# A change to a kernel

A Trainium2 kernel in Tile for eight cores. Each change is traced through the code before it is run; then its result is given, and at the end why.

## The inputs

From the reference program:

~~~python
kernel_name = 'mk_macaron_d1_jaxref_r8_138754'
~~~

The reference program's inputs, by name, type and shape, before any split over the cores:

~~~text
L0_attn_x: bfloat16 [2, 1024, 128]
L0_attn_Wq: bfloat16 [128, 128]
L0_attn_bq: bfloat16 [128]
L0_attn_Wk: bfloat16 [128, 1024]
L0_attn_bk: bfloat16 [1024]
L0_attn_Wv: bfloat16 [128, 1024]
L0_attn_bv: bfloat16 [1024]
L0_attn_Wo: bfloat16 [1024, 128]
L0_attn_bo: bfloat16 [128]
L0_attn_Wc: bfloat16 [8, 64]
L0_ffn_group_centroids: bfloat16 [8, 128]
L0_ffn_expert_centroids: bfloat16 [32, 128]
L0_ffn_bias: bfloat16 [32]
L0_ffn_wg: bfloat16 [32, 128, 256]
L0_ffn_wu: bfloat16 [32, 128, 256]
L0_ffn_wd: bfloat16 [32, 256, 128]
L0_ffn_sg: bfloat16 [128, 256]
L0_ffn_su: bfloat16 [128, 256]
L0_ffn_sd: bfloat16 [256, 128]
~~~

## The kernel

This version passes the check below.

~~~python
import contextlib
import numpy as np
import concourse.bass as bass
from concourse import mybir
F32 = mybir.dt.float32
BF = mybir.dt.bfloat16
AF = mybir.ActivationFunctionType
OP = mybir.AluOpType
AX = mybir.AxisListType
R8 = ("core_a", "core_b", "hbm")
GROUPS = [list(range(8))]
E, G, H, D = 32, 8, 256, 128
CAP = 320
def input_shard_spec():
    return {
        "L0_attn_x": (None, R8, None),
        "L0_attn_Wq": (None, R8),
        "L0_attn_bq": (R8,),
        "L0_attn_Wk": (None, R8),
        "L0_attn_Wv": (None, R8),
    }
def kernel(tc, ins, outs):
    nc = tc.nc
    st = contextlib.ExitStack()
    with st:
        st.enter_context(tc.manual_schedule(engines={mybir.EngineType.PE, mybir.EngineType.DVE}))
        clock = [0.0]
        chains = []
        def spawn(gen, delay=0.0):
            chains.append([clock[0] + delay, gen])
        nested = [False]
        def tick(dt):
            clock[0] += dt
            if nested[0]:
                return
            nested[0] = True
            due = [c for c in chains if c[0] <= clock[0]]
            for c in due:
                with tc.high_priority():
                    lat = next(c[1], None)
                if lat is None:
                    chains.remove(c)
                else:
                    c[0] = clock[0] + lat
            nested[0] = False
        def drain(gen):
            if nested[0]:
                for _ in gen:
                    pass
                chains[:] = [c for c in chains if c[1] is not gen]
            while any(c[1] is gen for c in chains):
                tick(0.25)
        cst = st.enter_context(tc.sbuf_pool(name="cst", bufs=1))
        sb = st.enter_context(tc.sbuf_pool(name="sb", bufs=1))
        ps = st.enter_context(tc.psum_pool(name="ps", bufs=1))
        dram = st.enter_context(tc.tile_pool(name="dram", bufs=3, space=bass.MemoryType.DRAM))
        def psA(name, shape=(128, 512), dt=F32):
            return ps.tile(list(shape), dt, name=name, tag="A", bufs=6)
        def psX(name, shape, dt=F32):
            return ps.tile(list(shape), dt, name=name, tag="X", bufs=2)
        def after(dmas, mm):
            for d in dmas:
                tc.add_manual_dep(d.ins, mm.ins.name, mybir.DependencyInfo(
                    mybir.DependencyClass.Sync, mybir.DependencyReason.DATA), reason="pace the weight loads")
        x_bf = cst.tile([128, 2, D], BF, name="x_bf")
        cent_bf = cst.tile([G + E, D], BF, name="cent_bf")
        sgu = cst.tile([128, 2, H], BF, name="sgu")
        bias_bf = cst.tile([128, E], BF, name="bias_bf")
        nc.sync.dma_start(out=x_bf[:], in_=ins["L0_attn_x"].rearrange("b p d -> p b d"))
        nc.scalar.dma_start(out=cent_bf[0:G, :], in_=ins["L0_ffn_group_centroids"][:, :])
        nc.sync.dma_start(out=cent_bf[G:, :], in_=ins["L0_ffn_expert_centroids"][:, :])
        nc.scalar.dma_start(out=bias_bf[:], in_=ins["L0_ffn_bias"][:].unsqueeze(0).broadcast_to([128, E]))
        nc.sync.dma_start(out=sgu[:, 0, :], in_=ins["L0_ffn_sg"][:, :])
        nc.sync.dma_start(out=sgu[:, 1, :], in_=ins["L0_ffn_su"][:, :])
        wg = cst.tile([128, E, H], BF, name="wg")
        wu = cst.tile([128, E, H], BF, name="wu")
        wd = cst.tile([128, E, 2, D], BF, name="wd")
        sd = cst.tile([128, 2, D], BF, name="sd")
        warm = cst.tile([128, 512], BF, name="warm")
        nc.vector.memset(warm[:], 0.0)
        dum = cst.tile([128, 1], F32, name="dum")
        nc.vector.memset(dum[:], 0.0)
        nc.scalar.activation(out=dum[:], in_=dum[:], func=AF.Silu)
        pwm = psA("pwm")
        def warmup(n):
            for _ in range(n):
                nc.tensor.matmul(pwm[:], lhsT=warm[:, 0:128], rhs=warm[:], start=True, stop=True)
        def wload(c0, c1):
            a = nc.sync.dma_start(out=wg[:, c0:c1, :], in_=ins["L0_ffn_wg"][c0:c1].rearrange("e d h -> d e h"))
            b = nc.sync.dma_start(out=wu[:, c0:c1, :], in_=ins["L0_ffn_wu"][c0:c1].rearrange("e d h -> d e h"))
            return [a, b]
        def wdload(c0, c1):
            return [nc.sync.dma_start(
                out=wd[:, c0:c1, :, :], in_=ins["L0_ffn_wd"][c0:c1].rearrange("e (p j) d -> p e j d", j=2))]
        wload(0, 2)
        wload(2, 4)
        wload(4, 8)
        nc.sync.dma_start(out=sd[:], in_=ins["L0_ffn_sd"].rearrange("(p j) d -> p j d", j=2))
        wload(8, 12)
        wload(12, 16)
        wload(16, 20)
        tab = np.zeros((8, 8, 128), np.float32)
        for r in range(8):
            tab[r, :r, :] = 1.0
        tabd = nc.inline_tensor(tab)
        rmask = cst.tile([8, 128], F32, name="rmask")
        pid = nc.sync.partition_id()
        nc.sync.dma_start(out=rmask[:], in_=tabd[bass.ds(pid, 1), :, :].rearrange("o k m -> (o k) m"))
        idb = cst.tile([128, 128], BF, name="idb")
        idf = cst.tile([128, 128], F32, name="idf")
        for t in (idb, idf):
            nc.gpsimd.memset(t[:], 0.0)
            nc.gpsimd.affine_select(out=t[:], in_=t[:], compare_op=OP.not_equal, fill=1.0, base=0,
                                    pattern=[[-1, 128]], channel_multiplier=1)
        cpow = cst.tile([128, 2], F32, name="cpow")
        nc.vector.memset(cpow[:], -0.5)
        ones_bf = cst.tile([128, 128], BF, name="ones_bf")
        nc.vector.memset(ones_bf[:], 1.0)
        ones8 = cst.tile([8, 128], F32, name="ones8")
        nc.vector.memset(ones8[:], 1.0)
        tri = cst.tile([128, 128], BF, name="tri")
        x0 = sb.tile([128, 2, D], F32, name="x0")
        def ln_stats(xt, bs, nm):
            n = len(bs)
            s6 = sb.tile([128, n, 6], F32, name="s6" + nm)
            mv = sb.tile([128, n, 2], F32, name="mv" + nm)
            rstd = sb.tile([128, n], F32, name="rstd" + nm)
            ve = sb.tile([128, n], F32, name="ve" + nm)
            for k, b in enumerate(bs):
                nc.vector.bn_stats(out=s6[:, k, :], in_=xt[:, b, :])
            for k, b in enumerate(bs):
                nc.vector.bn_aggr(out=mv[:, k, :], in_=s6[:, k, :])
            nc.vector.tensor_scalar(out=ve[:], in0=mv[:, :, 1], scalar1=1e-5, scalar2=None, op0=OP.add)
            nc.gpsimd.tensor_tensor(out=rstd[:], in0=ve[:], in1=cpow[:, 0:n], op=OP.pow)
            return mv, rstd
        ch = cst.tile([128, G + E], BF, name="ch")
        cl = cst.tile([128, G + E], BF, name="cl")
        def centroids():
            n = G + E
            c6 = sb.tile([n, 6], F32, name="c6")
            cmv = sb.tile([n, 2], F32, name="cmv")
            cn = sb.tile([n, D], F32, name="cn")
            css = sb.tile([n, 1], F32, name="css")
            crn = sb.tile([n, 1], F32, name="crn")
            nc.vector.bn_stats(out=c6[:], in_=cent_bf[:])
            nc.vector.bn_aggr(out=cmv[:], in_=c6[:])
            nc.vector.scalar_tensor_tensor(out=css[:], in0=cmv[:, 0:1], scalar=cmv[:, 0:1], in1=cmv[:, 1:2], op0=OP.mult, op1=OP.add)
            nc.vector.tensor_scalar(out=css[:], in0=css[:], scalar1=float(D), scalar2=1e-24, op0=OP.mult, op1=OP.max)
            nc.gpsimd.tensor_tensor(out=crn[:], in0=css[:], in1=cpow[0:n, 0:1], op=OP.pow)
            yield
            nc.vector.tensor_scalar(out=cn[:], in0=cent_bf[:], scalar1=cmv[:, 0:1], scalar2=crn[:], op0=OP.subtract, op1=OP.mult)
            pc = psA("pc", [128, n])
            nc.tensor.transpose(pc[:], cn[:], idf[0:n, 0:n])
            nc.scalar.copy(out=ch[:], in_=pc[:])
            nc.vector.tensor_tensor(out=cl[:], in0=pc[:], in1=ch[:], op=OP.subtract)
        class Moe:
            def __init__(self, xt, bs, nm, n_early, n_pe, chunks, prior=None, src=None):
                self.n_pe, self.chunks = n_pe, chunks
                self.xt, self.bs, self.nm, self.n_early, self.prior = xt, bs, nm, n_early, prior
                self.src = xt if src is None else src
                self.n = len(bs)
                self.slow = 1.0
                self.ngated = 0
                self.W = 128 * self.n
                self.misc = psA
                self.acc = {}
                self.nacc = {b: 0 for b in bs}
            def stats(self):
                nm, n, W, xt = self.nm, self.n, self.W, self.src
                self.mv, self.rstd = ln_stats(xt, self.bs, nm)
                if xt is x_bf:
                    pr = psA("pr" + nm, [128, n, 128], BF)
                    for k, b in enumerate(self.bs):
                        nc.tensor.transpose(pr[:, k, :], xt[:, b, :], idb[:])
                    self.sT = [sb.tile([128, W], BF, name="xr" + nm)]
                    nc.scalar.copy(out=self.sT[0][:], in_=pr[:].rearrange("p k t -> p (k t)"))
            def normed(self):
                nm, n, W, xt, mv, rstd = self.nm, self.n, self.W, self.src, self.mv, self.rstd
                raw = xt is x_bf
                dt = BF if raw else F32
                xh = sb.tile([128, n, D], dt, name="xh" + nm)
                for k, b in enumerate(self.bs):
                    nc.vector.tensor_scalar(out=xh[:, k, :], in0=xt[:, b, :], scalar1=mv[:, k, 0:1],
                                            scalar2=rstd[:, k:k + 1], op0=OP.subtract, op1=OP.mult)
                self.xh = xh
            def turned(self):
                nm, n, W, xh = self.nm, self.n, self.W, self.xh
                raw = self.src is x_bf
                dt = BF if raw else F32
                ident = idb if raw else idf
                self.xT = sb.tile([128, W], BF, name="xT" + nm)
                pT = psA("pT" + nm, [128, n, 128], dt)
                for k in range(n):
                    nc.tensor.transpose(pT[:, k, :], xh[:, k, :], ident[:])
                pTf = pT[:].rearrange("p k t -> p (k t)")
                nc.scalar.copy(out=self.xT[:], in_=pTf)
                if not raw:
                    xTl = sb.tile([128, W], BF, name="xTl" + nm)
                    nc.vector.tensor_tensor(out=xTl[:], in0=pTf, in1=self.xT[:], op=OP.subtract)
                    self.sT = [self.xT, xTl]
            def inverse(self):
                nm, n, mv, rstd = self.nm, self.n, self.mv, self.rstd
                raw = self.src is x_bf
                n2 = sb.tile([128, n], F32, name="n2" + nm)
                self.inv = sb.tile([128, n], F32, name="inv" + nm)
                nc.vector.tensor_tensor(out=n2[:], in0=rstd[:], in1=rstd[:], op=OP.mult)
                nc.vector.scalar_tensor_tensor(out=n2[:], in0=n2[:], scalar=float(D), in1=mv[:, :, 1], op0=OP.mult, op1=OP.mult)
                nc.vector.tensor_scalar(out=n2[:], in0=n2[:], scalar1=1e-24, scalar2=None, op0=OP.max)
                nc.gpsimd.tensor_tensor(out=self.inv[:], in0=n2[:], in1=cpow[:, 0:n], op=OP.pow)
                if raw:
                    nc.gpsimd.tensor_tensor(out=self.inv[:], in0=self.inv[:], in1=rstd[:], op=OP.mult)
            def scores(self):
                nm, n = self.nm, self.n
                psc = self.misc("psc" + nm, [128, n, G + E])
                for k in range(n):
                    pairs = [(self.sT[0], ch), (self.sT[0], cl)] + [(t, ch) for t in self.sT[1:]]
                    for q, (t, c) in enumerate(pairs):
                        nc.tensor.matmul(psc[:, k, :], lhsT=t[:, k * 128:(k + 1) * 128], rhs=c[:],
                                         start=(q == 0), stop=(q == len(pairs) - 1))
                self.psc = psc
            def select(self):
                nm, n, sc = self.nm, self.n, self.psc
                t8 = sb.tile([128, n, 8], F32, name="t8" + nm)
                pen = sb.tile([128, n, G], F32, name="pen" + nm)
                bp = sb.tile([128, n, E], F32, name="bp" + nm)
                mk = sb.tile([128, n, E], F32, name="mk" + nm)
                e8 = sb.tile([128, n, 8], F32, name="e8" + nm)
                msk = sb.tile([128, n, E], BF, name="msk" + nm)
                self.msk = msk
                for k in range(n):
                    nc.vector.max(out=t8[:, k, :], in_=sc[:, k, 0:G])
                for k in range(n):
                    nc.vector.tensor_scalar(out=pen[:, k, :], in0=sc[:, k, 0:G], scalar1=t8[:, k, 3:4], scalar2=-1e9,
                                            op0=OP.is_lt, op1=OP.mult)
                for k in range(n):
                    nc.vector.tensor_tensor(
                        out=bp[:, k, :].rearrange("p (g q) -> p g q", q=4),
                        in0=bias_bf[:].rearrange("p (g q) -> p g q", q=4),
                        in1=pen[:, k, :].unsqueeze(2).broadcast_to([128, G, 4]), op=OP.add)
                for k in range(n):
                    nc.vector.scalar_tensor_tensor(out=mk[:, k, :], in0=sc[:, k, G:], scalar=self.inv[:, k:k + 1],
                                                   in1=bp[:, k, :], op0=OP.mult, op1=OP.add)
                for k in range(n):
                    nc.vector.max(out=e8[:, k, :], in_=mk[:, k, :])
                for k in range(n):
                    nc.vector.tensor_scalar(out=msk[:, k, :], in0=mk[:, k, :], scalar1=e8[:, k, 3:4], scalar2=None, op0=OP.is_ge)
                self.mk, self.e8 = mk, e8
            def count(self):
                nm, n, msk, mk, e8 = self.nm, self.n, self.msk, self.mk, self.e8
                pct = self.misc("pct" + nm, [1, n * E])
                mm = nc.tensor.matmul(pct[:], lhsT=ones_bf[:, 0:1], rhs=msk[:].rearrange("p k e -> p (k e)"), start=True, stop=True)
                if self is A:
                    after(wdload(12, 16) + wdload(0, 4), mm)
                cnt = sb.tile([1, n * E], F32, name="cnt" + nm)
                self.cnts = sb.tile([8, n * E], F32, name="cnts" + nm)
                nc.vector.tensor_copy(out=cnt[:], in_=pct[:])
                with tc.collective(replica_groups=GROUPS, shared_outs=[self.cnts[:]], sems=1) as cc:
                    (recv,) = cc.sems
                    inc = cc.remote_dma_broadcast_einops(self.cnts[:], cnt[:], remote_sem=recv, repeat="R p f -> S (R p) f")
                    cc.wait_inc(recv, inc, acquire=[self.cnts[:]])
                nb = sb.tile([128, n], F32, name="nb" + nm)
                nc.gpsimd.tensor_scalar(out=nb[:], in0=e8[:, :, 0], scalar1=-0.5, scalar2=None, op0=OP.mult)
                th = sb.tile([128, n, E], F32, name="th" + nm)
                for k in range(n):
                    nc.scalar.activation(out=th[:, k, :], in_=mk[:, k, :], func=AF.Tanh, scale=0.5, bias=nb[:, k:k + 1])
                om = sb.tile([128, n, E], F32, name="om" + nm)
                self.exs = sb.tile([128, n, E], F32, name="exs" + nm)
                nc.gpsimd.tensor_scalar(out=om[:], in0=th[:], scalar1=-1.0, scalar2=1.0, op0=OP.mult, op1=OP.add)
                nc.gpsimd.tensor_scalar(out=th[:], in0=th[:], scalar1=1.0, scalar2=None, op0=OP.add)
                yield 1.4
                nc.vector.reciprocal(out=om[:], in_=om[:])
                nc.gpsimd.tensor_tensor(out=th[:], in0=th[:], in1=om[:], op=OP.mult)
                nc.gpsimd.tensor_tensor(out=self.exs[:], in0=th[:], in1=msk[:], op=OP.mult)
                yield 1.0
                self.den = sb.tile([128, n], F32, name="den" + nm)
                nc.vector.tensor_reduce(out=self.den[:], in_=self.exs[:], axis=AX.X, op=OP.add)
                nc.vector.reciprocal(out=self.den[:], in_=self.den[:])
            def position(self):
                nm, n, W = self.nm, self.n, self.W
                pos = self.misc("pos" + nm, [128, n, E])
                for k, b in enumerate(self.bs):
                    mms = [(tri[:], self.msk[:, k, :]), (rmask[:], self.cnts[:, k * E:(k + 1) * E])]
                    if b == 1:
                        first = self.cnts[:, 0:E] if n == 2 else self.prior.cnts[:, 0:E]
                        mms.append((ones8[:], first))
                    for q, (l, r) in enumerate(mms):
                        self.pos_mm = nc.tensor.matmul(pos[:, k, :], lhsT=l, rhs=r, start=(q == 0), stop=(q == len(mms) - 1))
                self.pos = pos
                if self is A:
                    after(wdload(16, 20) + wdload(4, 8) + wdload(8, 12), self.pos_mm)
            def weigh(self):
                nm, n, pos = self.nm, self.n, self.pos
                fl = lambda t: t[:].rearrange("p k e -> p (k e)")
                den = self.den
                gk = sb.tile([128, n, E], F32, name="gk" + nm)
                gate = sb.tile([128, n, E], BF, name="gate" + nm)
                nc.vector.scalar_tensor_tensor(out=fl(gk), in0=fl(pos), scalar=float(CAP), in1=fl(self.exs), op0=OP.is_lt, op1=OP.mult)
                nc.vector.tensor_tensor(out=gate[:], in0=gk[:], in1=den[:].unsqueeze(2).broadcast_to([128, n, E]), op=OP.mult)
                self.gate = gate
            def gates(self):
                nm, n, W, gate = self.nm, self.n, self.W, self.gate
                e0, nk = self.n_early, self.n_pe
                self.gb = sb.tile([128, E, W], BF, name="gb" + nm, tag="gb%d" % n, bufs=3 - n)
                per = 512 // W
                for e in range(e0, e0 + nk, per):
                    pg = psA("pgb", [128, per, W])
                    for k in range(per):
                        for t in range(n):
                            nc.tensor.matmul(pg[:, k, t * 128:(t + 1) * 128],
                                             lhsT=gate[:, t, e + k:e + k + 1].broadcast_to([128, 128]), rhs=idb[:], start=True, stop=True)
                    nc.scalar.copy(out=self.gb[:, e:e + per, :], in_=pg[:])
                pgt = self.misc("pgt" + nm, [E, n, 128], BF)
                for k in range(n):
                    nc.tensor.transpose(pgt[:, k, :], gate[:, k, :], idb[:])
                gT = sb.tile([E, W], BF, name="gT" + nm)
                nc.vector.tensor_copy(out=gT[:], in_=pgt[:].rearrange("e k t -> e (k t)"))
                gd = dram.tile([E, W], BF, name="gd" + nm)
                nc.sync.dma_start(out=gd[:], in_=gT[:])
                reads = []
                for c, step in self.chunks:
                    reads.append(nc.sync.dma_start(out=self.gb[:, c:c + step, :],
                                      in_=gd[c:c + step, :].unsqueeze(0).broadcast_to([128, step, W])))
                if self is A:
                    after(wload(22, 24) + wdload(20, 24) + wload(24, 28) + wdload(24, 28)
                          + wload(28, 32) + wdload(28, 32), reads[0])
            def up(self, es, c0, c1, evac_u=False):
                w = c1 - c0
                m = len(es)
                N = m * 2 * w
                pgt = psA("pg")
                put = psA("pu")
                pg = pgt[:, 0:N].rearrange("p (e j t) -> p e j t", e=m, j=2)
                pu = put[:, 0:N].rearrange("p (e j t) -> p e j t", e=m, j=2)
                gated = es[0] is not None and es[0] >= self.n_early
                xg = None
                if gated:
                    xg = sb.tile([128, m, w], BF, name="xg", bufs=6)
                    e0 = es[0]
                    eng = nc.vector if self.ngated < 2 else nc.gpsimd
                    self.ngated += 1
                    eng.tensor_tensor(out=xg[:], in0=self.xT[:, c0:c1].unsqueeze(1).broadcast_to([128, m, w]),
                                            in1=self.gb[:, e0:e0 + m, c0:c1], op=OP.mult)
                for k, e in enumerate(es):
                    wv_ = (sgu[:, 0, :] if e is None else wg[:, e, :]).rearrange("p (q j) -> p j q", j=2)
                    for j in range(2):
                        nc.tensor.matmul(pg[:, k, j, :], lhsT=wv_[:, j, :], rhs=self.xT[:, c0:c1], start=True, stop=True)
                for k, e in enumerate(es):
                    wv_ = (sgu[:, 1, :] if e is None else wu[:, e, :]).rearrange("p (q j) -> p j q", j=2)
                    for j in range(2):
                        self.last = nc.tensor.matmul(pu[:, k, j, :], lhsT=wv_[:, j, :],
                                                     rhs=(xg[:, k, :] if gated else self.xT[:, c0:c1]), start=True, stop=True)
                def post():
                    s = sb.tile([128, 512], BF, name="s", bufs=4)
                    nc.scalar.activation(out=s[:, 0:N], in_=pgt[:, 0:N], func=AF.Silu)
                    if es[0] is None or gated:
                        h = sb.tile([128, 512], BF, name="h", bufs=6)
                    else:
                        h = sb.tile([128, 512], BF, name="hraw", bufs=20)
                    uin = put
                    if evac_u:
                        uin = sb.tile([128, 512], BF, name="u", bufs=4)
                        nc.scalar.copy(out=uin[:, 0:N], in_=put[:, 0:N])
                    nc.vector.tensor_tensor(out=h[:, 0:N], in0=s[:, 0:N], in1=uin[:, 0:N], op=OP.mult)
                    return h[:, 0:N].rearrange("p (e j t) -> p e j t", e=m, j=2)
                return post
            def gate_h(self, es, h, c0, c1):
                w = c1 - c0
                m = len(es)
                if True:
                    hg = sb.tile([128, m, 2, w], BF, name="hg", bufs=4)
                    for k, e in enumerate(es):
                        nc.vector.tensor_tensor(out=hg[:, k], in0=h[:, k],
                                                in1=self.gb[:, e, c0:c1].unsqueeze(1).broadcast_to([128, 2, w]), op=OP.mult)
                    return hg
            def down(self, es, h, c0, c1):
                w = c1 - c0
                for k, e in enumerate(es):
                    for j in range(2):
                        wj = sd[:, j, :] if e is None else wd[:, e, j, :]
                        for t in range(w // 128):
                            b = self.bs[c0 // 128 + t]
                            if b not in self.acc:
                                self.acc[b] = psX("acc" + self.nm, [128, 128])
                            n = self.nacc[b]
                            mm = nc.tensor.matmul(self.acc[b][:], lhsT=h[:, k, j, t * 128:(t + 1) * 128], rhs=wj,
                                             start=(n == 0), stop=(n == 2 * (E + 1) - 1))
                            self.nacc[b] += 1
                            self.last = mm
            def finish(self, b, xo):
                nc.vector.scalar_tensor_tensor(out=xo, in0=self.acc[b][:], scalar=0.5, in1=self.xt[:, b, :], op0=OP.mult, op1=OP.add)
            def chain(self):
                slow = self.slow
                self.stats()
                yield 1.1 * slow
                self.normed()
                yield 0.25 * slow
                self.turned()
                self.inverse()
                yield 0.6 * slow
                yield from self.routing()
            def routing(self):
                self.scores()
                yield 0.2
                self.select()
                yield 1.6 * self.slow
                yield from self.count()
                yield 1.2 * self.slow
                self.position()
                yield 0.25
                self.weigh()
                yield 0.4
                self.gates()
        x1 = sb.tile([128, 2, D], F32, name="x1")
        NA = 12
        NJ = 20
        A = Moe(x0, [0, 1], "a", n_early=NA, n_pe=8, chunks=[(0, 4), (4, 8), (20, 4), (24, 8)], src=x_bf)
        class Stream:
            def __init__(self):
                self.wait, self.acts, self.nu = [], [], 0
            def act(self, lag):
                while len(self.wait) > lag:
                    M, es, post, c0, c1, keep = self.wait.pop(0)
                    h = post()
                    if keep is not None:
                        keep(es, h)
                    else:
                        self.acts.append((M, es, h, c0, c1))
            def downs(self, lag):
                while len(self.acts) > lag:
                    M, es, h, c0, c1 = self.acts.pop(0)
                    M.down(es, h, c0, c1)
                    for b in M.bs:
                        if M.nacc.get(b) == 2 * (E + 1):
                            del M.nacc[b]
                            M.done(b)
                    tick(0.26 if len(es) * (c1 - c0) > 128 else 0.13)
            def unit(self, M, es, c0, c1, keep=None, dt=0.53):
                self.nu += 1
                post = M.up(es, c0, c1, evac_u=(self.nu % 2 == 0))
                self.wait.append((M, es, post, c0, c1, keep))
                tick(dt)
                self.act(1)
            def early(self, M, lst, n, c0, c1):
                for _ in range(min(n, len(lst))):
                    es, h = lst.pop(0)
                    self.acts.append((M, es, M.gate_h(es, h, c0, c1), c0, c1))
            def flush(self):
                self.act(0)
                yield 0.9
                while self.acts:
                    self.downs(len(self.acts) - 1)
                    yield 0.1
        warmup(18)
        A.stats()
        cen = centroids()
        next(cen)
        warmup(4)
        A.normed()
        A.turned()
        for _ in cen:
            pass
        A.inverse()
        nc.gpsimd.tensor_copy(out=x0[:], in_=x_bf[:])
        nc.gpsimd.affine_select(out=tri[:], in_=ones_bf[:], compare_op=OP.is_gt, fill=0.0, base=0,
                                pattern=[[1, 128]], channel_multiplier=-1)
        S = Stream()
        early = [[], []]
        def keep_a(es, h):
            for b in range(2):
                early[b].append((es, h[:, :, :, b * 128:(b + 1) * 128]))
        S.unit(A, [None], 0, 256)
        spawn(A.routing())
        tick(0)
        for e in range(NA):
            S.unit(A, [e], 0, 256, keep=keep_a, dt=0.7)
            if e == 7:
                after(wload(20, 22), A.last)
        while not hasattr(A, "gb"):
            tick(0.25)
        for e in range(NA, NJ):
            S.unit(A, [e], 0, 256)
            if e >= NA + 2:
                for b in range(2):
                    S.early(A, early[b], 1, b * 128, (b + 1) * 128)
            S.downs(4)
        wk = cst.tile([128, 128], BF, name="wk")
        wv = cst.tile([128, 128], BF, name="wv")
        wq = cst.tile([128, 16], BF, name="wq")
        bq = cst.tile([128, 2], BF, name="bq")
        wo = cst.tile([128, 8, D], BF, name="wo")
        bvT = cst.tile([128, 8], BF, name="bvT")
        bo = cst.tile([1, D], BF, name="bo")
        wcbd = cst.tile([128, 128], BF, name="wcbd")
        kw = cst.tile([128, 128], BF, name="kw")
        wqp = cst.tile([128, 2, 128], BF, name="wqp")
        bqp = cst.tile([128, 2], F32, name="bqp")
        kb = cst.tile([128, 1], F32, name="kb")
        bob = cst.tile([128, D], F32, name="bob")
        vsb = cst.tile([128, 16, 2, 65], BF, name="vsb")
        onef = cst.tile([1, 128], F32, name="onef")
        nc.gpsimd.memset(wcbd[:], 0.0)
        nc.gpsimd.memset(bq[:], 0.0)
        def attn_loads(mm):
            def ld(**kw):
                after([nc.sync.dma_start(**kw)], mm)
            with nc.allow_non_contiguous_dma(reason="small weights"):
                ld(out=wk[:], in_=ins["L0_attn_Wk"][:, :])
                ld(out=wv[:], in_=ins["L0_attn_Wv"][:, :])
                ld(out=wq[:], in_=ins["L0_attn_Wq"][:, :])
                ld(out=wo[:], in_=ins["L0_attn_Wo"].rearrange("(r k) d -> k r d", k=128))
                ld(out=bvT[:], in_=ins["L0_attn_bv"].rearrange("(r k) -> k r", k=128))
                ld(out=bo[:], in_=ins["L0_attn_bo"][:].unsqueeze(0))
                for h in range(2):
                    ld(out=wcbd[64 * h:64 * h + 64, 32 * h:32 * h + 8], in_=ins["L0_attn_Wc"].rearrange("d l -> l d"))
                    ld(out=bq[32 * h:32 * h + 8, h:h + 1], in_=ins["L0_attn_bq"][8 * h:8 * h + 8].unsqueeze(1))
        def attn_setup():
            nc.gpsimd.memset(wqp[:], 0.0)
            nc.gpsimd.memset(vsb[:, :, :, 64:65], 1.0)
            nc.gpsimd.memset(kb[:], 0.0)
            nc.gpsimd.memset(onef[:], 1.0)
            for h in range(2):
                nc.gpsimd.tensor_copy(out=wqp[:, h, 32 * h:32 * h + 8], in_=wq[:, 8 * h:8 * h + 8])
            nc.gpsimd.tensor_copy(out=bqp[:], in_=bq[:])
            pw = psA("pw", [128, 128], BF)
            nc.tensor.transpose(pw[:], wk[:], idb[:])
            wkT = sb.tile([128, 128], BF, name="wkT")
            nc.scalar.copy(out=wkT[:], in_=pw[:])
            yield 0.6
            pk = psA("pk", [128, 128])
            nc.tensor.matmul(pk[:], lhsT=wkT[:], rhs=wcbd[:], start=True, stop=True)
            nc.scalar.copy(out=kw[:], in_=pk[:])
            yield 0.3
            pb = psA("pb", [1, 128])
            for r in range(8):
                nc.tensor.matmul(pb[:], lhsT=bvT[:, r:r + 1], rhs=wo[:, r, :], start=(r == 0), stop=(r == 7))
            br = sb.tile([1, 128], F32, name="br")
            nc.vector.tensor_tensor(out=br[:], in0=pb[:], in1=bo[:], op=OP.add)
            yield 0.6
            pbb = psA("pbb", [128, 128])
            nc.tensor.matmul(pbb[:], lhsT=onef[:], rhs=br[:], start=True, stop=True)
            nc.scalar.copy(out=bob[:], in_=pbb[:])
        hT = [cst.tile([128, 128], BF, name=f"hT{b}") for b in range(2)]
        hA = [cst.tile([128, 8, 128], BF, name=f"hA{b}") for b in range(2)]
        x1b = sb.tile([128, 2, D], F32, name="x1b")
        def gather_h(b):
            A.finish(b, x1[:, b, :])
            mv, rstd = ln_stats(x1, [b], f"h{b}")
            yield 1.9
            xh = sb.tile([128, D], BF, name="xhb", bufs=2)
            nc.vector.tensor_scalar(out=xh[:], in0=x1[:, b, :], scalar1=mv[:, 0, 0:1],
                                    scalar2=rstd[:, 0:1], op0=OP.subtract, op1=OP.mult)
            yield 0.25
            pT = psA("pTb", [128, 128], BF)
            nc.tensor.transpose(pT[:], xh[:], idb[:])
            nc.vector.tensor_copy(out=hT[b][:], in_=pT[:])
            with tc.collective(replica_groups=GROUPS, shared_outs=[hA[b][:]], sems=1) as cc:
                (recv,) = cc.sems
                inc = cc.remote_dma_broadcast_einops(hA[b][:], hT[b][:], remote_sem=recv, repeat="R p f -> S p R f")
                cc.wait_inc(recv, inc, acquire=[hA[b][:]])
        gather = [gather_h(b) for b in range(2)]
        A.done = lambda b: spawn(gather[b])
        attn_loads(A.last)
        for b in range(2):
            c0, c1 = b * 128, (b + 1) * 128
            for e in range(NJ, E, 2):
                S.unit(A, [e, e + 1], c0, c1)
                S.early(A, early[b], 2 if e == NJ + 2 else 1, c0, c1)
                S.downs(3)
                if b == 1 and e == NJ + 4:
                    spawn(attn_setup())
            S.early(A, early[b], 99, c0, c1)
        qm = [cst.tile([128, 8, 2, 128], BF, name=f"qm{b}") for b in range(2)]
        kt = [cst.tile([128, 1024], BF, name=f"kt{b}") for b in range(2)]
        yT = [cst.tile([128, 1024], BF, name=f"yT{b}") for b in range(2)]
        yTr = [cst.tile([128, 8, 128], BF, name=f"yTr{b}") for b in range(2)]
        def proj(b, c):
            hf = hA[b][:].rearrange("p r t -> p (r t)")
            cs = slice(c * 512, (c + 1) * 512)
            for h in range(2):
                pq = psA("pq")
                nc.tensor.matmul(pq[:], lhsT=wqp[:, h, :], rhs=hf[:, cs], start=True, stop=True)
                qo = qm[b][:, c * 4:c * 4 + 4, h, :]
                qi = pq[:].rearrange("p (i t) -> p i t", i=4)
                if h == 0 and b == 0 and c == 0:
                    nc.scalar.activation(out=qo, in_=qi, func=AF.Identity, bias=bqp[:, h:h + 1])
                else:
                    nc.vector.tensor_scalar(out=qo, in0=qi, scalar1=bqp[:, h:h + 1], scalar2=None, op0=OP.add)
                yield 0.5
            pkk = psA("pkk")
            nc.tensor.matmul(pkk[:], lhsT=kw[:], rhs=hf[:, cs], start=True, stop=True)
            if b == 0 and c == 0:
                nc.scalar.activation(out=kt[b][:, cs], in_=pkk[:], func=AF.Identity, bias=kb[:])
            else:
                nc.vector.tensor_scalar(out=kt[b][:, cs], in0=pkk[:], scalar1=kb[:], scalar2=None, op0=OP.add)
            yield 0.5
            pv = psA("pv", [128, 4, 2, 64])
            for jj in range(4):
                j8 = c * 4 + jj
                nc.tensor.matmul(pv[:, jj, :, :].rearrange("p h l -> p (h l)"), lhsT=hf[:, j8 * 128:(j8 + 1) * 128],
                                 rhs=wv[:], start=True, stop=True)
            nc.vector.tensor_copy(out=vsb[:, b * 8 + c * 4:b * 8 + c * 4 + 4, :, 0:64], in_=pv[:])
        def attend(b, then, mids):
            blocks = [(i, j) for i in range(8) for j in range(i + 1)]
            where = {}
            todo = [0, 2, 4, 6]
            late = []
            def finish(i):
                while len(late) >= 2:
                    drain(late[0])
                if i == 2:
                    while fl in [c[1] for c in chains] or S.acts:
                        tick(0.1)
                    tick(0.1)
                pyx = psX("py", [128, 512])
                py = pyx[:, 0:260].rearrange("p (g c) -> p g c", g=4)
                for k in range(2):
                    for h in range(2):
                        for j in range(i + k + 1):
                            pt, q = where[i + k, j]
                            nc.tensor.matmul(py[:, 2 * k + h, :], lhsT=pt[:, q, h, :], rhs=vsb[:, b * 8 + j, h, :],
                                             start=(j == 0), stop=(j == i + k))
                rs = sb.tile([128, 4], F32, name="rs", bufs=3)
                nc.vector.reciprocal(out=rs[:], in_=py[:, :, 64])
                ys = sb.tile([128, 4, 64], BF, name="ys", bufs=3)
                nc.vector.tensor_tensor(out=ys[:], in0=py[:, :, 0:64], in1=rs[:].unsqueeze(2).broadcast_to([128, 4, 64]), op=OP.mult)
                def turn():
                    pyt = pyx[:, 264:392].bitcast(BF)
                    for k in range(2):
                        nc.tensor.transpose(pyt[:, k * 128:(k + 1) * 128], ys[:, 2 * k:2 * k + 2, :].rearrange("p h l -> p (h l)"), idb[:])
                    nc.vector.tensor_copy(out=yT[b][:, i * 128:(i + 2) * 128], in_=pyt)
                    late.pop(0)
                    if i == 6:
                        spawn(then)
                        yield 0
                    yield from ()
                late.append(turn())
                spawn(late[-1], 1.1)
                tick(0.18 * (i + 2))
            nch = len(blocks) // 2
            LAG = 4
            for c in range(nch + LAG):
                if c < nch:
                    blk = blocks[c * 2:(c + 1) * 2]
                    pS = psA("pS", [128, 2, 256])
                    pt = sb.tile([128, 2, 2, 128], BF, name="pt", bufs=16)
                    for q, (i, j) in enumerate(blk):
                        where[i, j] = (pt, q)
                        nc.tensor.matmul(pS[:, q, :], lhsT=kt[b][:, j * 128:(j + 1) * 128],
                                         rhs=qm[b][:, i, :, :].rearrange("p h t -> p (h t)"), start=True, stop=True)
                    nc.scalar.activation(out=pt[:].rearrange("p n h t -> p n (h t)"), in_=pS[:], func=AF.Exp, scale=0.125)
                    for q, (i, j) in enumerate(blk):
                        if i == j:
                            nc.gpsimd.affine_select(out=pt[:, q, :, :], in_=pt[:, q, :, :], compare_op=OP.is_ge, fill=0.0,
                                                    base=0, pattern=[[0, 2], [1, 128]], channel_multiplier=-1)
                    tick(0.27)
                if c in mids:
                    mids[c]()
                done = (c - LAG + 1) * 2
                while todo and (todo[0] + 2) * (todo[0] + 3) // 2 <= done:
                    finish(todo.pop(0))
        def exchange_y(b):
            with tc.collective(replica_groups=GROUPS, shared_outs=[yTr[b][:]], sems=1) as cc:
                (recv,) = cc.sems
                inc = cc.remote_dma_broadcast_einops(yTr[b][:], yT[b][:].rearrange("p (s f) -> p s f", s=8), remote_sem=recv,
                                                     rearrange="R p S f -> S p R f")
                cc.wait_inc(recv, inc, acquire=[yTr[b][:]])
        x2 = sb.tile([128, 2, D], F32, name="x2")
        def out_proj(b):
            pa = psA("pao", [128, 128])
            for r in range(8):
                nc.tensor.matmul(pa[:], lhsT=yTr[b][:, r, :], rhs=wo[:, r, :], start=(r == 0), stop=(r == 7))
            return pa
        x3 = sb.tile([128, 2, D], BF, name="x3")
        xall = [cst.tile([128, 8, 128], BF, name=f"xall{b}") for b in range(2)]
        NE = [16, 16]
        CH = [(24, 4), (0, 4), (28, 4), (4, 4), (8, 8)]
        C = [Moe(x2, [0], "c", n_early=NE[0], n_pe=8, chunks=CH)]
        C[0].slow = 1.2
        C.append(Moe(x2, [1], "d", n_early=NE[1], n_pe=8, chunks=CH, prior=C[0]))
        C[1].slow = 1.5
        def prep(b):
            exchange_y(b)
            nc.gpsimd.tensor_tensor(out=x1b[:, b, :], in0=x1[:, b, :], in1=bob[:], op=OP.add)
            yield 2.6
            pa = out_proj(b)
            yield 0.5
            nc.vector.tensor_tensor(out=x2[:, b, :], in0=pa[:], in1=x1b[:, b, :], op=OP.add)
            yield from C[b].chain()
        def second():
            yield from proj(0, 1)
            while gather[1] in [c[1] for c in chains] or S.acts:
                yield 0.5
            yield 2.6
            yield from proj(1, 0)
            yield from proj(1, 1)
        prep0, prep1 = prep(0), prep(1)
        drain(gather[0])
        fl = S.flush()
        spawn(fl)
        tick(0)
        nc.scalar.activation(out=dum[:], in_=dum[:], func=AF.Exp)
        for _ in proj(0, 0):
            pass
        sec = second()
        spawn(sec)
        attend(0, prep0, {})
        drain(sec)
        attend(1, prep1, {})
        def emit_out(b):
            with tc.collective(replica_groups=GROUPS, shared_outs=[xall[b][:]], sems=1) as cc:
                (recv,) = cc.sems
                inc = cc.remote_dma_broadcast_einops(xall[b][:], x3[:, b, :], remote_sem=recv, repeat="R p f -> S p R f")
                cc.wait_inc(recv, inc, acquire=[xall[b][:]])
            nc.sync.dma_start(out=outs[0][b].rearrange("(r p) d -> p r d", r=8), in_=xall[b][:])
        for M, b in ((C[0], 0), (C[1], 1)):
            M.done = lambda b, M=M: (M.finish(b, x3[:, b, :]), emit_out(b))
        nc_early = [[], []]
        for b in range(2):
            M = C[b]
            while not hasattr(M, "mk"):
                tick(0.25)
            lst = nc_early[b]
            keep = lambda es, h, lst=lst: lst.append((es, h))
            S.unit(M, [None], 0, 128)
            for e in range(0, M.n_early, 2):
                S.unit(M, [e, e + 1], 0, 128, keep=keep)
                S.downs(max(0, 2 - e // 2))
            while not hasattr(M, "gb"):
                tick(0.25)
            for e in range(M.n_early, E, 2):
                S.unit(M, [e, e + 1], 0, 128)
                if e >= M.n_early + 6:
                    S.early(M, lst, 1 if e < M.n_early + 10 else 2, 0, 128)
                S.downs(3)
            while lst:
                S.early(M, lst, 1, 0, 128)
                S.downs(3)
        for _ in S.flush():
            pass
~~~

## The check

Each version is built for the chip and then run in the instruction-level simulator with its race detector on. The run must end, and the outputs must be finite and agree with the reference within bounds. A version can fail by a data race, a semaphore race, a deadlock, NaN or inf, wrong values, a read of memory that it has not written, or a refusal by the build. The simulator fills memory that was never written with NaN and refuses most reads of bytes that still belong to an earlier tile. Tile gives a tile its slot at its first write; tiles of one tag take their slots in the order in which the code first writes them, while other ready work may be reordered; a deadlock over slots is found when the kernel is built.

## Change 1, to the kernel above

~~~diff
--- before.py
+++ after.py
@@ -498,6 +498,8 @@
         bob = cst.tile([128, D], F32, name="bob")
         vsb = cst.tile([128, 16, 2, 65], BF, name="vsb")
         onef = cst.tile([1, 128], F32, name="onef")
+        onec = cst.tile([128, 1], F32, name="onec")
+        nc.gpsimd.memset(onec[:], 1.0)
         nc.gpsimd.memset(wcbd[:], 0.0)
         nc.gpsimd.memset(bq[:], 0.0)
         def attn_loads(mm):
@@ -599,6 +601,53 @@
                 nc.tensor.matmul(pv[:, jj, :, :].rearrange("p h l -> p (h l)"), lhsT=hf[:, j8 * 128:(j8 + 1) * 128],
                                  rhs=wv[:], start=True, stop=True)
             nc.vector.tensor_copy(out=vsb[:, b * 8 + c * 4:b * 8 + c * 4 + 4, :, 0:64], in_=pv[:])
+        rsall = [cst.tile([128, 16], F32, name=f"rsall{b}") for b in range(2)]
+        def guard(b):
+            cl = sb.tile([128, 16], F32, name=f"cl{b}")
+            ok = sb.tile([128, 1], F32, name=f"ok{b}")
+            nok = sb.tile([1, 1], mybir.dt.int32, name=f"nok{b}")
+            nc.vector.tensor_scalar(out=cl[:], in0=rsall[b][:], scalar1=1e-30, scalar2=1e20, op0=OP.max, op1=OP.min)
+            nc.vector.scalar_tensor_tensor(out=cl[:], in0=cl[:], scalar=1.0, in1=rsall[b][:], op0=OP.mult, op1=OP.is_equal,
+                                           accum_out=ok[:])
+            yield 0.4
+            pn = psA("pn", [1, 1])
+            nc.tensor.matmul(pn[:], lhsT=ok[:], rhs=onec[:], start=True, stop=True)
+            nc.vector.tensor_copy(out=nok[:], in_=pn[:])
+            yield 0.4
+            rv = nc.values_load(nok[0:1, 0:1])
+            with tc.If(rv < 2048):
+                attend_max(b)
+        def attend_max(b):
+            for i in range(8):
+                n = (i + 1) * 128
+                ym = sb.tile([128, 2, 64], BF, name="ym")
+                for h in range(2):
+                    sS = sb.tile([128, 1024], F32, name="sS")
+                    for c in range(0, n, 512):
+                        w = min(512, n - c)
+                        pS = psA("pSm")
+                        nc.tensor.matmul(pS[:, 0:w], lhsT=qm[b][:, i, h, :], rhs=kt[b][:, c:c + w], start=True, stop=True)
+                        nc.vector.tensor_copy(out=sS[:, c:c + w], in_=pS[:, 0:w])
+                    nc.gpsimd.affine_select(out=sS[:, n - 128:n], in_=sS[:, n - 128:n], compare_op=OP.is_ge, fill=-3e38, base=0,
+                                            pattern=[[-1, 128]], channel_multiplier=1)
+                    mx = sb.tile([128, 1], F32, name="mx")
+                    sm = sb.tile([128, 1], F32, name="sm")
+                    nc.vector.tensor_reduce(out=mx[:], in_=sS[:, 0:n], axis=AX.X, op=OP.max)
+                    nc.vector.tensor_scalar(out=sS[:, 0:n], in0=sS[:, 0:n], scalar1=mx[:], scalar2=None, op0=OP.subtract)
+                    pm = sb.tile([128, 1024], BF, name="pm")
+                    nc.scalar.activation(out=pm[:, 0:n], in_=sS[:, 0:n], func=AF.Exp, scale=0.125)
+                    pym = psX("pym", [128, 65])
+                    for j in range(i + 1):
+                        pT = psA("pTm", [128, 128], BF)
+                        nc.tensor.transpose(pT[:], pm[:, j * 128:(j + 1) * 128], idb[:])
+                        ptm = sb.tile([128, 128], BF, name="ptm", bufs=2)
+                        nc.vector.tensor_copy(out=ptm[:], in_=pT[:])
+                        nc.tensor.matmul(pym[:], lhsT=ptm[:], rhs=vsb[:, b * 8 + j, h, :], start=(j == 0), stop=(j == i))
+                    nc.vector.reciprocal(out=sm[:], in_=pym[:, 64:65])
+                    nc.vector.tensor_scalar(out=ym[:, h, :], in0=pym[:, 0:64], scalar1=sm[:], scalar2=None, op0=OP.mult)
+                pyt = psX("pytm", [128, 128], BF)
+                nc.tensor.transpose(pyt[:], ym[:].rearrange("p h l -> p (h l)"), idb[:])
+                nc.vector.tensor_copy(out=yT[b][:, i * 128:(i + 1) * 128], in_=pyt[:])
         def attend(b, then, mids):
             blocks = [(i, j) for i in range(8) for j in range(i + 1)]
             where = {}
@@ -619,10 +668,10 @@
                             pt, q = where[i + k, j]
                             nc.tensor.matmul(py[:, 2 * k + h, :], lhsT=pt[:, q, h, :], rhs=vsb[:, b * 8 + j, h, :],
                                              start=(j == 0), stop=(j == i + k))
-                rs = sb.tile([128, 4], F32, name="rs", bufs=3)
-                nc.vector.reciprocal(out=rs[:], in_=py[:, :, 64])
+                rs = rsall[b][:, 2 * i:2 * i + 4]
+                nc.vector.reciprocal(out=rs, in_=py[:, :, 64])
                 ys = sb.tile([128, 4, 64], BF, name="ys", bufs=3)
-                nc.vector.tensor_tensor(out=ys[:], in0=py[:, :, 0:64], in1=rs[:].unsqueeze(2).broadcast_to([128, 4, 64]), op=OP.mult)
+                nc.vector.tensor_tensor(out=ys[:], in0=py[:, :, 0:64], in1=rs.unsqueeze(2).broadcast_to([128, 4, 64]), op=OP.mult)
                 def turn():
                     pyt = pyx[:, 264:392].bitcast(BF)
                     for k in range(2):
@@ -630,6 +679,7 @@
                     nc.vector.tensor_copy(out=yT[b][:, i * 128:(i + 2) * 128], in_=pyt)
                     late.pop(0)
                     if i == 6:
+                        yield from guard(b)
                         spawn(then)
                         yield 0
                     yield from ()
~~~

### Trace

1. Diff, in order.
   - `onec`: fp32 [128,1], memset on gpsimd.
   - `rsall[b]`: fp32 [128,16] in `cst`.
   - `guard(b)`: new SBUF tiles `cl`, `ok`, `nok`; PSUM `pn` (tag A); a register load; a `tc.If`.
   - `attend_max(b)`: `ym`, `sS`, `mx`, `sm`, `pm`, `ptm`; `pSm`, `pTm` in tag A; `pym`, `pytm` in tag X; overwrites `yT[b]`.
   - `finish`: `rs` becomes a slice of `rsall[b]`.
   - `turn` for i == 6: runs `guard(b)` before `spawn(then)`.

2. Coverage of `rsall`. The slice is `2 * i:2 * i + 4` for i = 0, 2, 4, 6, giving 0:4, 4:8, 8:12, 12:16. All 16 columns are written by `reciprocal` before the guard's first read, which follows `finish(6)` on DVE. Nothing unwritten is read.

3. The guard's arithmetic. Each row attends at least to itself, so denominators are positive sums of exponentials; with ordinary scores the reciprocal lies between 1e-30 and 1e20. The clamp returns the same value, `is_equal` gives 1, and summing 16 columns gives 16. The matmul `lhsT=ok[:], rhs=onec[:]` contracts 128 partitions: [1,1] = 2048, exact in fp32 and in int32. `rv < 2048` is false. Should the accumulator mean something else, the fallback would run, so its values matter too.

4. Fallback values. For i = 7, n = 1024: c = 0 and 512, each w = 512, one bank. For i = 0, n = 128, w = 128. For i = 4, n = 640: w = 512 then 128. `sS[:, 0:n]` is fully written before the reduce. The mask keeps p - t >= 0, key not after query, on the diagonal block. After the max is subtracted, the exponent keeps scale 0.125, and division by column 64 of `pym` restores the softmax. `ym` is [128, 2*64], its transpose lands in `yT[b]` columns i*128, the layout the fast path writes. The fallback gives the same answer.

5. Operand legality. Matmul and transpose outputs are in PSUM; bf16 inputs transpose into bf16 PSUM tiles; gpsimd touches only `sS` and `onec`, both SBUF, which respects the Trainium skill's PSUM page: GpSimd has no PSUM access. DVE instructions take at most one PSUM tensor. `pSm` is 2048 bytes, exactly a bank. `tc.If(rv < n)` is a documented form. Nothing here is illegal.

6. SBUF in bytes per partition.
   - `cst` before: weights 49152; early constants 5952; attention constants through `onef` 9184; `hT`..`xall` 29184. Sum 93472.
   - `sb` before: x0, x1, x1b, x2, x3 4608; gb 32768, pt 16384, hraw 20480, h 6144, s 4096, u 4096, hg 4096, xg 3072, sum 91136; layernorm 672; centroids 640; Moe a 4672; c and d 5312; wkT, br, xhb, ys 2816, plus the old rs 96. Without rs: 109856.
   - Added: sS 4096, pm 2048, ptm 512, ym 256, rsall 128, cl 128, ok and nok 128, onec 32, mx and sm 64: 7392.
   - Total 93472 + 109856 + 7392 = 210720, against about 208 KiB = 212992 in the skill's SBUF page. About 2.2 KiB remain at 32-byte rounding: it fits, narrowly.

7. X slots at guard(0). Question: can `pym` need a slot while both are held by `py` tiles whose `turn` comes later in PE order? `finish(6)` does `spawn(late[-1], 1.1)` and then ticks 1.44, so the turn runs inside that tick. Guard yields 0.4 twice. After `attend(0)` comes `drain(sec)`, ticking 0.25. `sec` has to wait out gather[1] (about 2.15), a poll of 0.5, 2.6, and six yields of 0.5: near 8 after flush. From `finish(2)` to the end is 0.72 + 9*0.27 + 1.08 + 1.44, near 5.7. About 2 remain, so the If is emitted inside the drain, before any `py` of `attend(1)`.
   Even if it slipped, the first `finish` of `attend(1)` comes only at c = 5 and holds one slot. A's accumulators are finished, since `second` waits for gather[1]. X is free.

8. X slots at guard(1). Turns 4 and 6 have run. C[0]'s accumulator may hold one slot. Inside the If `pym` for h = 0 is read by `reciprocal` and `tensor_scalar` before `pym` for h = 1 is written, then `pytm`, each consumed at once. One free slot suffices.

9. A slots at guard(1). `S.unit` calls `tick(dt)` before `self.act(1)`, so two units can be waiting: four tiles `pg`, `pu`. The prep0 chain can hold `psc` or `pos`: five. The sixth serves `pn`, `pSm`, `pTm`, each consumed by the next DVE copy. No instruction inside needs a later release, so no cycle forms.

10. Rotations inside the fallback. `sS` (one slot) for h = 1 waits on ACT's exp of h = 0, which needs only earlier DVE work and the free `pm`; `pm` waits on PE transposes already earlier in order. `ym` waits on the transpose into `pytm`. All edges point backward.

11. Control and ordering. PE waits for `nok`, which needs DVE's copy, which needs the `pn` matmul, earlier on PE: acyclic. No collective is inside the If, so a core-dependent branch removes no remote increment. `yT[b]` is read by `exchange_y`, spawned through `then` after the guard, so fast-path and fallback writes precede it; Tile tracks those accesses. In Python, `late.pop(0)` runs before the guard, so later `drain(late[0])` calls are unaffected, and the spawn still occurs once.

12. Forecast. No fault follows from the printed lines. The riskiest access is PSUM allocation inside the If beside open accumulators; consumption of each tile before the next closes it. Residual risk is the narrow SBUF margin and how the builder treats a conditional under manual scheduling, which the lines do not show. A pass is expected.

Verdict before the run: it passes the check (chance of passing: 58 in 100).

### Result

The version deadlocked.

~~~text
concourse.bass_interp.DeadlockException: Deadlock detected!
Tile pSm_2338 (needed by I-2335, BassTileConditionalBlock from kernel.py::618) is waiting for a slot of tag 'A' of pool 'ps' (bufs=6); only 1 of that tag's slots is held (by pu_2319), but this control-flow block can't start until as many are free as its body uses.
If the tiles on a line above must be live at the same time, raise bufs= for their tag or give some of them another tag.
Core 0, ins I-3013, InstTensorTensor from kernel.py::363 deadlocked waiting for instruction I-2335, BassTileConditionalBlock from kernel.py::618 to start in instruction I-3013
Core 0, ins I-3016, InstMatmult from kernel.py::346 deadlocked waiting for instruction I-2999, InstMatmult from kernel.py::642 to start in instruction I-3016
Core 0, ins I-3016, InstMatmult from kernel.py::346 deadlocked waiting for instruction I-2335, BassTileConditionalBlock from kernel.py::618 to start in instruction I-3016
Core 0, ins I-3017, InstMatmult from kernel.py::346 deadlocked waiting for instruction I-2999, InstMatmult from kernel.py::642 to start in instruction I-3017
Core 0, ins I-3017, InstMatmult from kernel.py::346 deadlocked waiting for instruction I-3016, InstMatmult from kernel.py::346 to start in instruction I-3017
Core 0, ins I-3018, InstMatmult from kernel.py::346 deadlocked waiting for instruction I-3017, InstMatmult from kernel.py::346 to start in instruction I-3018
Core 0, ins I-3019, InstMatmult from kernel.py::346 deadlocked waiting for instruction I-3017, In
~~~

## Trying a fix

Block I-2335, the `tc.If` at line 618, needs for `pSm_2338` as many tag A slots as its body uses. The loops of `attend_max` take more than six `pSm` and `pTm`, so likely all six, yet `pu_2319` holds one. Only units emitted after `attend(1)` leave a `pu` open there, so this is guard(1): `S.unit` ticks before `self.act(1)`. The reader of `pu` follows the block in DVE's manual order. `pym` and `pytm` ask tag X the same. The body must claim no PSUM slot: two banks first written before the If serve it. Two, because a transpose clears a bank's written bits and would break `pym`'s sum.

~~~diff
--- before.py
+++ after.py
@@ -611,12 +611,14 @@
                                            accum_out=ok[:])
             yield 0.4
-            pn = psA("pn", [1, 1])
-            nc.tensor.matmul(pn[:], lhsT=ok[:], rhs=onec[:], start=True, stop=True)
-            nc.vector.tensor_copy(out=nok[:], in_=pn[:])
+            pn = psA("pn")
+            nc.tensor.matmul(pn[0:1, 0:1], lhsT=ok[:], rhs=onec[:], start=True, stop=True)
+            nc.vector.tensor_copy(out=nok[:], in_=pn[0:1, 0:1])
             yield 0.4
+            pym = psA("pym")
+            nc.vector.memset(pym[:], 0.0)
             rv = nc.values_load(nok[0:1, 0:1])
             with tc.If(rv < 2048):
-                attend_max(b)
-        def attend_max(b):
+                attend_max(b, pn, pym)
+        def attend_max(b, pS, pym):
             for i in range(8):
                 n = (i + 1) * 128
@@ -626,5 +628,4 @@
                     for c in range(0, n, 512):
                         w = min(512, n - c)
-                        pS = psA("pSm")
                         nc.tensor.matmul(pS[:, 0:w], lhsT=qm[b][:, i, h, :], rhs=kt[b][:, c:c + w], start=True, stop=True)
                         nc.vector.tensor_copy(out=sS[:, c:c + w], in_=pS[:, 0:w])
@@ -637,16 +638,15 @@
                     pm = sb.tile([128, 1024], BF, name="pm")
                     nc.scalar.activation(out=pm[:, 0:n], in_=sS[:, 0:n], func=AF.Exp, scale=0.125)
-                    pym = psX("pym", [128, 65])
                     for j in range(i + 1):
-                        pT = psA("pTm", [128, 128], BF)
-                        nc.tensor.transpose(pT[:], pm[:, j * 128:(j + 1) * 128], idb[:])
+                        pT = pS[:, 0:64].bitcast(BF)
+                        nc.tensor.transpose(pT, pm[:, j * 128:(j + 1) * 128], idb[:])
                         ptm = sb.tile([128, 128], BF, name="ptm", bufs=2)
-                        nc.vector.tensor_copy(out=ptm[:], in_=pT[:])
-                        nc.tensor.matmul(pym[:], lhsT=ptm[:], rhs=vsb[:, b * 8 + j, h, :], start=(j == 0), stop=(j == i))
+                        nc.vector.tensor_copy(out=ptm[:], in_=pT)
+                        nc.tensor.matmul(pym[:, 0:65], lhsT=ptm[:], rhs=vsb[:, b * 8 + j, h, :], start=(j == 0), stop=(j == i))
                     nc.vector.reciprocal(out=sm[:], in_=pym[:, 64:65])
                     nc.vector.tensor_scalar(out=ym[:, h, :], in0=pym[:, 0:64], scalar1=sm[:], scalar2=None, op0=OP.mult)
-                pyt = psX("pytm", [128, 128], BF)
-                nc.tensor.transpose(pyt[:], ym[:].rearrange("p h l -> p (h l)"), idb[:])
-                nc.vector.tensor_copy(out=yT[b][:, i * 128:(i + 1) * 128], in_=pyt[:])
+                pyt = pym[:, 264:328].bitcast(BF)
+                nc.tensor.transpose(pyt, ym[:].rearrange("p h l -> p (h l)"), idb[:])
+                nc.vector.tensor_copy(out=yT[b][:, i * 128:(i + 1) * 128], in_=pyt)
         def attend(b, then, mids):
             blocks = [(i, j) for i in range(8) for j in range(i + 1)]
~~~

The block then claims no PSUM slot, so an open `pu` or accumulator no longer stops it. Before it, tag A must carry `pn`, `pym`, one `pu` read by DVE and at most one chain tile, at most four of six; tiles read only by ACT can be released ahead. SBUF is unchanged. The risks are bitcast views inside the arm, tiles held across a conditional, and a further fault in the control flow that the deadlock hid. Chance of passing: 66 in 100.

The patched version passed the check.

The run confirms that the block starts once its body claims no PSUM slot; the patched version was not run on a chip. That all six slots were needed follows from the message: one of six was held, and the five free ones were not enough. The output does not say which arm was taken, so the pass does not by itself bear out the values of the fallback. "The body must claim no PSUM slot" is too strong: emitting the block where enough slots are free would also do. The patch cures the fault for the check and gives up the rotation of `pSm` and `pTm`. The tag X part was not tested alone.

## Why change 1 failed

The rule comes from the message: a control-flow block "can't start until as many are free as its body uses". Slots that the body could reuse in turn still count against its start. Before the change no `tc.If` stood in the kernel, so each tile in tags A and X asked for one slot at its own first write, and DVE reached the reader of an open `pu` in its order.

On a chip. The build stops while the instructions are being ordered, so no program exists and nothing reaches a chip.

The trace in hindsight. Step 9 went wrong. It counted five held tiles and let "the sixth" serve `pn`, `pSm` and `pTm` in turn, as in straight code. Its own count leaves one slot free for a body of 24 `pSm` and 72 `pTm` tiles. The step itself quoted `tick(dt)` before `self.act(1)`. With manual scheduling of DVE, which step 12 names as a risk, that order puts the readers of pending tiles behind the block.

Step 8's "One free slot suffices" rests on the same assumption for tag X; the message does not report that tag. So does the reserve case of step 7, which lets a `py` tile hold one of the two X slots and still calls X free. Step 11's "acyclic" followed only `nok` and left out the readers of `pu`. Step 12's "consumption of each tile before the next closes it" repeats the assumption of step 9. The patched version holds its two banks from before the `tc.If`, so there one free slot for each first write does suffice.

To carry over. When an If body takes tiles from a shared PSUM tag, compare the slots the whole body uses with those free at its start. Count as held any tile first written before the If that still has a use, a read or a further accumulating write, emitted after the If on a manually ordered engine.
